# Reordering of the survey loop's per-step work on the Vector, Scalar and Tensor engines

A Trainium2 kernel in raw Bass, reviewed for correctness before it was run.

## The reference

~~~python
import numpy as np
import jax
import jax.numpy as jnp
def _softmax(x, axis=-1):
    return jax.nn.softmax(x, axis=axis)
def _gelu(x):
    return jax.nn.gelu(x, approximate=True)
def _silu(x):
    return jax.nn.silu(x)
def _sigmoid(x):
    return jax.nn.sigmoid(x)
def _layernorm(x, axis=-1, eps=1e-05):
    m = jnp.mean(x, axis=axis, keepdims=True)
    v = jnp.var(x, axis=axis, keepdims=True)
    return (x - m) / jnp.sqrt(v + eps)
def _scatter_add(tgt, idx, src, axis=0):
    return tgt.at[idx].add(src)
def _segment_sum(src, seg, n):
    return jax.ops.segment_sum(src, seg, n)
kernel_name = 'mk_adj_preln_d2_adj_r2_6a01e2'
def setup_inputs(seed: int=0):
    np.random.seed(seed)
    _w = jnp.asarray
    def _rec_inputs():
        import jax
        import jax.numpy as jnp
        _gk = jax.random.key(seed)
        x = -0.0005207 + 1.001 * jax.random.normal(jax.random.fold_in(_gk, 1), (8192, 128), jnp.float32)
        _a = jax.random.bernoulli(jax.random.fold_in(_gk, 2), 0.000488281, (8192, 8192))
        _a = jnp.logical_or(_a, jnp.swapaxes(_a, -1, -2))
        _a = jnp.logical_or(_a, jnp.eye(8192, dtype=bool))
        adj = _a.astype(jnp.int32)
        return (x, adj)
    x, adj = _rec_inputs()
    def _L0_gnn_setup():
        import jax, jax.numpy as jnp
        import numpy as np
        ALPHA = 0.2
        NEG_INF = -9000000000000000.0
        key = jax.random.key(seed)
        k1, k2, k3, k4 = jax.random.split(key, 4)
        N, F_in, F_out = (4096, 128, 128)
        x = jax.random.normal(k1, (N, F_in), dtype=jnp.float32)
        adj = jax.random.randint(k2, (N, N), 0, 2, dtype=jnp.int32)
        W = jax.random.normal(k3, (F_in, F_out), dtype=jnp.float32) * (1.0 / np.sqrt(F_in))
        a = jax.random.normal(k4, (2 * F_out, 1), dtype=jnp.float32) * 0.05
        return {'x': x, 'adj': adj, 'W': W, 'a': a}
    _L0_gnn_all = _L0_gnn_setup()
    _L0_gnn_in = {k: v for k, v in _L0_gnn_all.items() if k in ('W', 'a')}
    del _L0_gnn_all
    def _L1_gnn_setup():
        import math
        import jax, jax.numpy as jnp
        import numpy as np
        N = 4096
        F_IN = 128
        F_OUT = 128
        key = jax.random.key(seed)
        ks = jax.random.split(key, 9)
        s = 1.0 / math.sqrt(F_IN)
        return {'x': jax.random.normal(ks[0], (N, F_IN), dtype=jnp.float32), 'adj': jax.random.randint(ks[1], (N, N), 0, 2, dtype=jnp.int32), 'Wq': jax.random.uniform(ks[2], (F_OUT, F_IN), jnp.float32, -s, s), 'bq': jax.random.uniform(ks[3], (F_OUT,), jnp.float32, -s, s), 'Wk': jax.random.uniform(ks[4], (F_OUT, F_IN), jnp.float32, -s, s), 'bk': jax.random.uniform(ks[5], (F_OUT,), jnp.float32, -s, s), 'Wv': jax.random.uniform(ks[6], (F_OUT, F_IN), jnp.float32, -s, s), 'bv': jax.random.uniform(ks[7], (F_OUT,), jnp.float32, -s, s)}
    _L1_gnn_all = _L1_gnn_setup()
    _L1_gnn_in = {k: v for k, v in _L1_gnn_all.items() if k in ('Wq', 'bq', 'Wk', 'bk', 'Wv', 'bv')}
    del _L1_gnn_all
    return {'x': x, 'adj': adj, 'L0_gnn_W': _L0_gnn_in['W'], 'L0_gnn_a': _L0_gnn_in['a'], 'L1_gnn_Wq': _L1_gnn_in['Wq'], 'L1_gnn_bq': _L1_gnn_in['bq'], 'L1_gnn_Wk': _L1_gnn_in['Wk'], 'L1_gnn_bk': _L1_gnn_in['bk'], 'L1_gnn_Wv': _L1_gnn_in['Wv'], 'L1_gnn_bv': _L1_gnn_in['bv']}
def reference(x, adj, L0_gnn_W, L0_gnn_a, L1_gnn_Wq, L1_gnn_bq, L1_gnn_Wk, L1_gnn_bk, L1_gnn_Wv, L1_gnn_bv):
    import jax
    import jax.numpy as jnp
    def _L0_gnn_ref(x, adj, W, a):
        import jax, jax.numpy as jnp
        import numpy as np
        ALPHA = 0.2
        NEG_INF = -9000000000000000.0
        h = x @ W
        F_out = h.shape[1]
        a1 = a[:F_out, 0]
        a2 = a[F_out:, 0]
        s1 = h @ a1
        s2 = h @ a2
        e = jax.nn.leaky_relu(s1[:, None] + s2[None, :], negative_slope=ALPHA)
        scores = jnp.where(adj > 0, e, NEG_INF)
        attention = jax.nn.softmax(scores, axis=1)
        h_prime = attention @ h
        return jax.nn.elu(h_prime)
    def _L1_gnn_ref(x, adj, Wq, bq, Wk, bk, Wv, bv):
        import math
        import jax, jax.numpy as jnp
        import numpy as np
        N = 4096
        F_IN = 128
        F_OUT = 128
        q = x @ Wq.T + bq
        k = x @ Wk.T + bk
        v = x @ Wv.T + bv
        d = q.shape[-1]
        scores = q @ k.T / jnp.sqrt(jnp.asarray(d, q.dtype))
        neg = jnp.asarray(-9000000000000000.0, scores.dtype)
        scores = jnp.where(adj > 0, scores, neg)
        attention = jax.nn.softmax(scores, axis=-1)
        att = attention @ v
        return jax.nn.elu(att)
    h = jnp.maximum(_layernorm(x, axis=-1), 0.0)
    x = x + _L0_gnn_ref(h, adj, L0_gnn_W, L0_gnn_a)
    h = jnp.maximum(_layernorm(x, axis=-1), 0.0)
    x = x + _L1_gnn_ref(h, adj, L1_gnn_Wq, L1_gnn_bq, L1_gnn_Wk, L1_gnn_bk, L1_gnn_Wv, L1_gnn_bv)
    return x
_drawn_inputs = setup_inputs
def setup_inputs(seed=0):
    import zlib
    import numpy as np
    out = dict(_drawn_inputs(seed))
    spreads = {}
    factors = {'L1_gnn_Wq': 4.857, 'L1_gnn_bq': 8.0, 'L1_gnn_Wk': 4.468, 'L1_gnn_bk': 8.0}
    for name, (base, spread) in spreads.items():
        noise = np.random.default_rng([zlib.crc32(name.encode()), seed]).standard_normal(out[name].shape)
        drawn = base * np.exp(spread * noise) if base else spread * noise
        out[name] = jnp.asarray(drawn.astype(out[name].dtype))
    for name, factor in factors.items():
        out[name] = (out[name] * factor).astype(out[name].dtype)
    return out
~~~

## The kernel before

This version passed the check below.

Parts that the change does not touch are left out, as marked.

~~~python
from contextlib import ExitStack
import concourse.bass as bass
from concourse import mybir
P = 128
F32 = mybir.dt.float32
F16 = mybir.dt.float16
BF16 = mybir.dt.bfloat16
I32 = mybir.dt.int32
U32 = mybir.dt.uint32
U16 = mybir.dt.uint16
ALU = mybir.AluOpType
ACT = mybir.ActivationFunctionType
AX = mybir.AxisListType
NEG = -9000000000000000.0
ALPHA = 0.2
EPS = 1e-05
SEGS = 16
PLACE = 64
PARTS = 8
WORDS = 8 * PARTS
DEPTH = 3
ROUND = 1.5 * 2 ** 29
SLOTS = 24
REGULAR = 6
OVER = SLOTS - REGULAR
OWN = 1 + REGULAR
CHUNKS = 3
ROWS = OWN + CHUNKS
QCOLS = CHUNKS * 128
GROUP = 4
QUARTERS = 4
WIDTH = 132
LISTED = 129
DEALT = 155
def two_layer_graph_attention(nc, x, adj, W, a, Wq, bq, Wk, bk, Wv, bv, out):
    N, D = x.shape
    assert D == P and N == SEGS * 512
    T = N // P
    G = T // GROUP
    SCALE = float(D) ** -0.5
    DE = D + 1
    QUARTER = N // QUARTERS
# ... lines 43 to 45 left out
    table0 = nc.dram_tensor("table0", [N + 1, WIDTH], F32, kind="Internal").ap()
    table1 = nc.dram_tensor("table1", [N + 1, D], F32, kind="Internal").ap()
    with ExitStack() as ctx:
        ARENA = 53000
        arena = ctx.enter_context(nc.sbuf_tensor("arena", [P, ARENA], F32))
        psum = ctx.enter_context(nc.psum_tensor("psum", [P, 8, 512], F32))
        sem = lambda name: ctx.enter_context(nc.semaphore(name))
# ... lines 53 to 70 left out
        X = place([T, D])
# ... lines 72 to 110 left out
        S = place([2, 1 + SLOTS])
# ... lines 112 to 212 left out
        V = [bank(0), bank(1)]
# ... lines 214 to 250 left out
        packed = sem("packed")
        top_done = sem("top_done")
        decoded = sem("decoded")
        second_done = sem("second_done")
# ... lines 255 to 347 left out
        WCH = 512
        WCHUNKS = N // WCH
        PER_QUARTER = max(QUARTER // WCH, 1)
        WTILES = WCH // P
# ... lines 352 to 354 left out
        PICK, LATE, DONE = 3, 6, 7
        PAIRS = T // 2
        UNITS = T // 2
        def live(t, lag):
            return not isinstance(t, int) or 0 <= t - lag < T
        def at_least(eng, what, n):
            if not isinstance(n, int) or n > 0:
                eng.wait_ge(what, n)
# ... lines 363 to 383 left out
        def _(sp):
# ... lines 385 to 399 left out
            def load_group(g):
                for b in range(GROUP):
# ... lines 402 to 411 left out
                    if not isinstance(s, int) or 5 <= s < T + 4:
                        at_least(sp, summed, s - 7)
                        load_self(s - 4, b)
                    if b == 0 and (not isinstance(g, int) or 0 <= g - 4 < G):
# ... lines 416 to 523 left out
        def _(dve):
# ... lines 525 to 542 left out
            DVE_CONSTS = 9 + SEGS
# ... lines 544 to 596 left out
            def keep_rows(i):
                ps = bank(4 + i % 2)[:, 0:2 * (D + 2)].rearrange("p (n d) -> p n d", n=2)
                dve.wait_ge(wh_done, i + 1)
                nc.vector.tensor_copy(self_s1[:, 2 * i:2 * i + 2, 1], ps[:, :, D + 1]).then_inc(s1_kept, 1)
                at_least(dve, table0_in[i % 4], 16 * (i // 4))
                nc.vector.tensor_copy(wh_rows[:, i % 4, :, 0:D + 2], ps).then_inc(wh_kept, 1)
            def extract(t, b, n):
# ... lines 604 to 606 left out
                if n == PARTS - 1:
                    ins.then_inc(top_done, 1)
            DECODE = 11
            def decode(pair, k, tile):
# ... lines 611 to 617 left out
                high = lambda v: v.bitcast(U16).rearrange("p (n w h) -> p n w h", n=2, h=2)[:, :, :, 1]
                dve.wait_ge(top_done, tile + 2)
                done(nc.vector.tensor_scalar(moved[:, :], flat, ROUND, None, ALU.add))
                after(1)
# ... lines 622 to 673 left out
            def split(tile, r, pair):
# ... lines 675 to 678 left out
                nc.vector.tensor_scalar(end_all[:, at], ends_ps, 1.0, None, ALU.mult).then_inc(split_done, 1)
            def mark(v, b, pair):
                dve.wait_ge(split_done, 3 * (pair + 1))
                nc.vector.tensor_scalar(from_end[:, :], iota16[:, :], end_all[:, bass.ds(v, 1)], None, ALU.is_ge)\
# ... lines 683 to 687 left out
            PICK_STEPS = 10
# ... lines 689 to 751 left out
                    nc.vector.scalar_tensor_tensor(out=acc_sb[:, k, 0:width], in0=Gt[:, r, c, 0:width], scalar=p10[:, k, c:c + 1],
                                                   in1=acc_sb[:, k, 0:width], op0=ALU.mult, op1=ALU.add).then_inc(chained, 1)
                else:
                    nc.vector.tensor_scalar(acc_sb[:, k, 0:width], Gt[:, r, 0, 0:width], p10[:, k, 0:1], None, ALU.mult)\
                      .then_inc(chained, 1)
            def add_slots(t, k, r):
                nc.vector.tensor_tensor(slots[:, :, :], Gt[:, r, 0:OWN, 0:DE], cut_k(p10[:, k, 0:OWN], DE), ALU.mult)\
                  .then_inc(chained, 1)
                dve.wait_ge(chained, OWN * T + 2 * t + 1)
                nc.vector.tensor_reduce(acc_sb[:, k, 0:DE], slots.rearrange("p c d -> p d c"), AX.X, ALU.add).then_inc(chained, 1)
            def total(tt, k, width):
                dve.wait_ge(acc_done, tt + 1)
                dve.wait_ge(chained, OWN * (tt + 1) if tt < T else OWN * T + 2 * (tt - T + 1))
                nc.vector.tensor_tensor(acc_sb[:, k, 0:width], acc_ps[k][:, 0:width], acc_sb[:, k, 0:width], ALU.add)\
                  .then_inc(summed, 1)
                dve.wait_ge(summed, tt + 1)
                nc.vector.reciprocal(rinv[:, k, :], acc_sb[:, k, width - 1:width]).then_inc(rinv_done, 1)
            def finish(w, tt, k):
                at = bass.ds(w, 1)
                at_least(dve, x_done, tt - 1)
                dve.wait_ge(post_done, tt + 1)
                nc.vector.scalar_tensor_tensor(out=y[:, k, :], in0=zexp[:, k, :], scalar=1.0, in1=pos[:, k, :],
                                               op0=ALU.min, op1=ALU.add).then_inc(y_done, 1)
                dve.wait_ge(y_done, tt + 1)
                nc.vector.scalar_tensor_tensor(out=X[:, at, :], in0=y[:, k:k + 1, :], scalar=-1.0, in1=X[:, at, :],
                                               op0=ALU.add, op1=ALU.add).then_inc(x_done, 1)
            def measure(w, b):
                dve.wait_ge(x_done, w + 1)
                nc.vector.bn_stats(stats[:, b, :], X[:, bass.ds(w, 1), :]).then_inc(stats_done, 1)
            def moments(g):
                def after(n):
                    dve.wait_ge(moment1, 9 * g + n)
                dve.wait_ge(stats_done, (g + 1) * GROUP)
                nc.vector.tensor_tensor(m_gap[:, :], stats[:, :, 1], stats[:, :, 4], ALU.subtract).then_inc(moment1, 1)
                nc.vector.tensor_tensor(m_sum[:, :], stats[:, :, 1], stats[:, :, 4], ALU.add).then_inc(moment1, 1)
                nc.vector.tensor_tensor(m_sq[:, :], stats[:, :, 2], stats[:, :, 5], ALU.add).then_inc(moment1, 1)
                after(1)
                nc.vector.scalar_tensor_tensor(out=m_gap[:, :], in0=m_gap[:, :], scalar=0.25, in1=m_gap[:, :],
                                               op0=ALU.mult, op1=ALU.mult).then_inc(moment1, 1)
                after(4)
                nc.vector.scalar_tensor_tensor(out=m_var[:, :], in0=m_sq[:, :], scalar=1.0 / D, in1=m_gap[:, :],
                                               op0=ALU.mult, op1=ALU.add).then_inc(moment1, 1)
            def polish(g):
                def after(n):
                    dve.wait_ge(moment1, 9 * g + n)
                dve.wait_ge(root_done, 2 * g + 2)
                nc.vector.tensor_tensor(m_sq[:, :], m_root[:, :], m_root[:, :], ALU.mult).then_inc(moment1, 1)
                after(6)
                nc.vector.scalar_tensor_tensor(out=m_sq[:, :], in0=m_var[:, :], scalar=EPS, in1=m_sq[:, :],
                                               op0=ALU.add, op1=ALU.mult).then_inc(moment1, 1)
                after(7)
                nc.vector.tensor_scalar(m_sq[:, :], m_sq[:, :], -0.5, 1.5, ALU.mult, ALU.add).then_inc(moment1, 1)
                after(8)
                at_least(dve, stage_done, g * GROUP)
                nc.vector.tensor_tensor(m_rstd[:, :], m_root[:, :], m_sq[:, :], ALU.mult).then_inc(moment1, 1)
                after(9)
                nc.vector.scalar_tensor_tensor(out=m_shift[:, :], in0=m_sum[:, :], scalar=-0.5, in1=m_rstd[:, :],
                                               op0=ALU.mult, op1=ALU.mult).then_inc(shift_done, 1)
            def survey(g):
                for b in range(GROUP):
                    t = g * GROUP + b
                    u, v, w = t - LATE, t - PICK, t - DONE
                    if b % 2 and live(t, 3):
                        split(t - 3, (t - 3) % GROUP, (t - 3) // 2)
                    if live(t, -1):
                        at_least(dve, packed, t)
                        hide_diag(t + 1, (b + 1) % 2)
                    if live(t, LATE):
                        score0(u, u % 2, u % GROUP, u // GROUP + 1)
                    if live(t, DONE):
                        weigh(w, w % 2, w % GROUP)
                    if live(t, PICK):
                        mark(v, v % GROUP, v // 2)
                    for n in range(PARTS):
                        if n < OWN and live(t, DONE):
                            add_slot(w, w % 2, w % GROUP, n, D + 3)
                        if live(t, 0):
                            extract(t, b, n)
                    if live(t, LATE):
                        maxima(u, u % 2, u % GROUP)
                    if live(t, DONE):
                        total(w, w % 2, D + 3)
                    if t < 3:
                        for i in range(12 * t, min(12 * t + 12, UNITS)):
                            keep_turned(i)
                            if i:
                                keep_rows(i - 1)
                        if t == 2:
                            keep_rows(UNITS - 1)
                    if live(t, 1):
                        pair = (t - 1) // 2
                        if b % 2:
                            decode(pair, pair % 2, t - 1)
                        list_tile(t - 1, pair)
                        if b % 2 == 0:
                            count(t - 2, (t - 2) % GROUP, pair)
                    if live(t, PICK):
                        pick(v, v % GROUP)
                    if live(t, DONE):
                        finish(w, w, w % 2)
                        measure(w, w % GROUP)
                    if live(t, LATE):
                        below(u, u % 2)
                    if b == 3 and 0 <= g - 2 < G:
                        polish(g - 2)
                    if b == 2 and 0 <= g - 2 < G:
                        moments(g - 2)
                    if t == T + 3:
                        judge()
                    if t == T + 5:
                        dve.wait_ge(bad_summed, 1)
                        nc.vector.tensor_scalar(flag[0:1, :], bad_ps, 0.5, None, ALU.is_gt).then_inc(flag_done, 1)
            def judge():
                dve.wait_ge(mask_done, QUARTERS * T)
                dve.wait_ge(split_done, 3 * PAIRS)
                nc.vector.tensor_reduce(sums[:, :], sum_all[:, :, :], AX.X, ALU.add).then_inc(bad_done, 1)
                nc.vector.tensor_tensor(counts[:, :], count_all[:, :], self_s1[:, :, 0], ALU.add).then_inc(bad_done, 1)
                nc.vector.tensor_scalar(is_over[:, :], end_all[:, :], float(QCOLS), None, ALU.is_gt).then_inc(bad_done, 1)
                dve.wait_ge(bad_done, 2)
                nc.vector.tensor_tensor(sums[:, :], sums[:, :], counts[:, :], ALU.not_equal).then_inc(bad_done, 1)
                nc.vector.tensor_scalar(is_bare[:, :], counts[:, :], 1.0, None, ALU.is_lt).then_inc(bad_done, 1)
                dve.wait_ge(bad_done, 5)
                nc.vector.tensor_reduce(bad[:, 0:1], sums[:, :], AX.X, ALU.max).then_inc(bad_done, 1)
                nc.vector.tensor_reduce(bad[:, 1:2], is_over[:, :], AX.X, ALU.max).then_inc(bad_done, 1)
                nc.vector.tensor_reduce(bad[:, 2:3], is_bare[:, :], AX.X, ALU.max).then_inc(bad_done, 1)
                dve.wait_ge(bad_done, 8)
                nc.vector.tensor_reduce(bad_row[:, :], bad[:, :], AX.X, ALU.max).then_inc(bad_done, 1)
            unrolled(survey, 19)
            dve.wait_ge(flag_done, 1)
            whole = dve.value_load(flag[0:1, 0:1], min_val=0, max_val=1)
            with dve.If(whole > 0):
                def moments(nth):
                    with dve.Fori(0, T) as i:
                        dve.sem_inc(in_step, 1)
                        nc.vector.bn_stats(stats_w[:, bass.ds(i, 1), :], X[:, bass.ds(i, 1), :]).then_inc(w_stats_done, 1)
                    dve.wait_ge(w_stats_done, nth * T)
                    nc.vector.tensor_tensor(gap_w[:, :], stats_w[:, :, 1], stats_w[:, :, 4], ALU.subtract).then_inc(w_gap_done, 1)
                    nc.vector.tensor_tensor(mean_w[:, :], stats_w[:, :, 1], stats_w[:, :, 4], ALU.add).then_inc(w_mean_done, 1)
                    nc.vector.tensor_tensor(var_w[:, :], stats_w[:, :, 2], stats_w[:, :, 5], ALU.add).then_inc(w_var_done, 1)
                    dve.wait_ge(w_gap_done, 2 * nth - 1)
                    nc.vector.scalar_tensor_tensor(out=gap_w[:, :], in0=gap_w[:, :], scalar=0.25, in1=gap_w[:, :],
                                                   op0=ALU.mult, op1=ALU.mult).then_inc(w_gap_done, 1)
# ... lines 894 to 992 left out
                            publish(t + 1, (b + 1) % GROUP)
                        if live(t, 3):
                            weigh(T + t - 3, m, back)
                        if live(t, 1):
                            keep_u(t - 1, (b - 1) % GROUP)
                        if live(t, 2):
                            score1(t - 2, r, k, G + g + (b - 2) // GROUP + 1)
                        if live(t, 3):
                            add_slots(t - 3, m, back)
                        if live(t, 2):
                            maxima(T + t - 2, k, r)
                        if live(t, 3):
                            total(T + t - 3, m, DE)
                        if live(t, 0):
                            prepare(t, b)
                        if live(t, 2):
                            below(T + t - 2, k)
                        if live(t, 4):
                            finish(t - 4, T + t - 4, k)
                nc.vector.tensor_scalar(scaled_bias[:, :], mix_bias[:, 1, :], SCALE, None, ALU.mult).then_inc(dve_consts, 1)
                dve.wait_ge(dve_consts, DVE_CONSTS + 3)
                publish(0, 0)
                unrolled(attend, G + 1)
        @block.scalar
        def _(act):
            flat = adj.rearrange("n m -> (n m)")
            act.dma_start(diag[:, :], flat[0:N * N:N + 1].rearrange("(t p) -> p t", p=P),
                          allow_slow_non_contiguous=True).then_inc(diag_in, 16)
            act.preload_act_table_set("natural_log_exp_and_others")
            act.wait_ge(pool_consts, 15)
            def read_quarter(tile, k, q, nth):
                act.wait_ge(adj_in[k][q], 16 * nth)
                nc.scalar.activation(mask[:, k, q * QUARTER:(q + 1) * QUARTER], adj_sb[:, k, q, :], ACT.Relu,
                                     accum_out=sum_all[:, bass.ds(tile, 1), q:q + 1].rearrange("p o c -> p (o c)"))\
                  .then_inc(mask_done, 1)
            def start_rows(i):
                at_least(act, h_turned, i - 1)
                for n in range(2):
                    m = 2 * i + n
                    nc.scalar.activation(h_rows[:, i % 2, n, :], X[:, m, :], ACT.Relu, bias=shift[:, m:m + 1],
                                         scale=rstd[:, m:m + 1]).then_inc(h_done, 1)
            for q in range(QUARTERS):
                read_quarter(0, 0, q, 1)
            act.wait_ge(moment0, 5)
            nc.scalar.activation(sd[:, :], var[:, :], ACT.Ln, bias=eps[:, 0:1]).then_inc(root0_done, 1)
            act.wait_ge(root0_done, 1)
            nc.scalar.activation(sd[:, :], sd[:, :], ACT.Exp, scale=-0.5).then_inc(root0_done, 1)
            read_quarter(1, 1, 0, 1)
            act.wait_ge(shift0_done, 1)
            def post(tt, k, src):
                act.wait_ge(rinv_done, tt + 1)
                nc.scalar.activation(pos[:, k, :], src, ACT.Relu, scale=rinv[:, k, :])
                nc.scalar.activation(zexp[:, k, :], src, ACT.Exp, scale=rinv[:, k, :]).then_inc(post_done, 1)
            def prob_rows(tt, k):
                act.wait_ge(max_done, tt + 1)
                nc.scalar.activation(p10[:, k, 0:OWN], S[:, k, 0:OWN], ACT.Exp, bias=neg_max[:, k, :]).then_inc(p_done, 1)
            def prob_over(tt, k):
                act.wait_ge(gap_done, tt + 1)
                nc.scalar.activation(p10[:, k, OWN:ROWS], gap[:, k, :], ACT.Exp).then_inc(p_done, 1)
            def survey(g):
                for b in range(GROUP):
                    t = g * GROUP + b
                    u, v, w = t - LATE, t - PICK, t - DONE
                    def quarter(q):
                        m = t + 2 if q == 0 else t + 1
                        if m < T:
                            if q == 0:
                                act.wait_ge(packed, m - 1)
                            read_quarter(m, m % 2, q, m // 2 + 1)
                    if live(t, DONE):
                        prob_over(w, w % 2)
                    quarter(1)
                    quarter(2)
                    if live(t, PICK):
                        act.wait_ge(deal_done, v + 1)
                        nc.scalar.activation(owned_list[:, v % GROUP, :, :], deal_ps[v % 2], ACT.Identity).then_inc(owned_done, 1)
                    if live(t, LATE):
                        prob_rows(u, u % 2)
                    if live(t, DONE):
                        post(w, w % 2, acc_sb[:, w % 2, 0:D])
                    quarter(3)
                    if t < 3:
                        for i in range(12 * t, min(12 * t + 12, UNITS)):
                            start_rows(i)
                    if b == 3 and 0 <= g - 2 < G:
                        act.wait_ge(moment1, 9 * (g - 2) + 5)
                        nc.scalar.activation(m_root[:, :], m_var[:, :], ACT.Ln, bias=eps[:, 0:1]).then_inc(root_done, 1)
                        act.wait_ge(root_done, 2 * (g - 2) + 1)
                        nc.scalar.activation(m_root[:, :], m_root[:, :], ACT.Exp, scale=-0.5).then_inc(root_done, 1)
                    if b < 2 and 0 <= g - 3 < G:
                        if b == 0:
                            act.wait_ge(shift_done, g - 2)
                            at_least(act, table1_in, 16 * (g - 3))
                        for n in (2 * b, 2 * b + 1):
                            nc.scalar.activation(stage[:, n:n + 1, :], X[:, bass.ds((g - 3) * GROUP + n, 1), :], ACT.Relu,
                                                 bias=m_shift[:, n:n + 1], scale=m_rstd[:, n:n + 1]).then_inc(stage_done, 1)
                    quarter(0)
            unrolled(survey, 19)
            act.wait_ge(flag_done, 1)
            whole = act.value_load(flag[0:1, 0:1], min_val=0, max_val=1)
            with act.If(whole > 0):
                def rows_h(m, to, signal):
                    nc.scalar.activation(to, X[:, bass.ds(m, 1), :], ACT.Relu, bias=shift_w[:, bass.ds(m, 1)],
                                         scale=rstd_w[:, bass.ds(m, 1)]).then_inc(signal, 1)
                for layer in range(2):
                    base = layer * T
                    def freed(i, layer=layer):
                        act.wait_ge(w_h_kept, i + layer * WCHUNKS)
                        act.wait_ge(w_h_turned, i + layer * WCHUNKS)
                    act.wait_ge(w_var_done, 2 * layer + 2)
                    nc.scalar.activation(sd_w[:, :], var_w[:, :], ACT.Sqrt, bias=eps[:, 0:1]).then_inc(w_sd_done, 1)
                    act.wait_ge(w_shift_done, layer + 1)
                    def stage_group(g, first, last):
                        if layer or not first:
                            freed(g)
                        for b in range(GROUP):
                            rows_h(g * GROUP + b, wstage[:, b:b + 1, :], w_h_done)
                    groups(act, stage_group)
                    with act.Fori(0, T) as i:
                        t = i + base
                        act.wait_ge(w_u_done, t + 1)
                        nc.scalar.activation(wUT[:, :], bank(6)[:, 0:P], ACT.Identity, bias=mix_col[:, layer:layer + 1])\
                          .then_inc(w_ut_done, 1)
                        act.wait_ge(w_cbias_done, t + 1)
                        for c in range(WCHUNKS):
                            act.wait_ge(w_s_done, WCHUNKS * t + c + 1)
                            nc.scalar.activation(wS[:, c * WCH:(c + 1) * WCH], wpsS[c % 2], ACT.Identity,
                                                 bias=wcbias[:, 0:1], scale=1.0 if layer == 0 else SCALE).then_inc(w_s_moved, 1)
                        act.wait_ge(w_nmax_done, t + 1)
                        nc.scalar.activation(wS[:, :], wS[:, :], ACT.Exp, bias=wnmax[:, 0:1], accum_out=wrsum[:, 0:1])\
                          .then_inc(w_exp_done, 1)
                        for c in range(WCHUNKS):
                            act.wait_ge(w_p_turned, WCHUNKS * t + c + 1)
                            if c >= 2:
                                act.wait_ge(w_pt_used, WCHUNKS * t + c - 1)
                            nc.scalar.activation(wPT[:, c % 2, :], wpsT[c % 2], ACT.Identity).then_inc(w_pt_done, 1)
                        act.wait_ge(w_zneg_done, t + 1)
                        nc.scalar.activation(wzexp[:, :], wzneg[:, :], ACT.Exp).then_inc(w_zexp_done, 1)
            with act.Else():
                def attend(g):
                    for b in range(GROUP):
                        t = g * GROUP + b
                        k = b % 2
                        if live(t, 4):
                            act.wait_ge(rinv_done, T + t - 3)
                            nc.scalar.activation(accn[:, k, :], acc_sb[:, k, 0:D], ACT.Identity, scale=rinv[:, k, :])\
                              .then_inc(accn_done, 1)
                        if live(t, 1):
                            act.wait_ge(own_done, t)
                            nc.scalar.activation(owned[:, (b - 1) % GROUP, :, :], own_ps[(b - 1) % 2], ACT.Identity)\
# ... lines 1143 to 1159 left out
        def _(pe):
# ... lines 1161 to 1165 left out
            pe.wait_ge(w_turned_sb, 1)
            nc.tensor.matmul(bank(3)[:, 0:1], wT[:, 0, :], a1_c, start=True, stop=True)
            nc.tensor.matmul(bank(3)[:, 1:2], wT[:, 0, :], a2_c, start=True, stop=True)
            nc.tensor.matmul(bank(3)[:, 2:3], wk_sb, bq_c, start=True, stop=True)
            nc.tensor.matmul(bank(3)[:, 128:256], spread[:, 1, :], wT[:, 0, :], start=True, stop=True)
            nc.tensor.matmul(bank(3)[:, 256:384], ones[0:1, 0:P], bvrow[0:1, :], start=True, stop=True)
            nc.tensor.matmul(bank(4)[:, 0:DE], wq_sb, wk_bk[:, :], start=True, stop=True)
            nc.tensor.matmul(bank(5)[:, 0:DE], spread[:, 0, :], wk_bk[:, :], start=True, stop=True).then_inc(mixed, 1)
            pe.wait_ge(dve_consts, 9 + SEGS)
            def pack(tile, k, segments):
                for s in segments:
                    if s % 4 == 0:
                        pe.wait_ge(mask_done, QUARTERS * tile + s // 4 + 1)
                    nc.tensor.matmul(V[k], shifted[:, s, :], mask[:, k, s * 512:(s + 1) * 512], start=(s == 0), stop=False)
            def pack_end(tile, k, n, seg):
                pe.wait_ge(off_done, tile + 1)
                hide = shifted[:, seg, :] if isinstance(seg, int) else \
                    shifted[:, bass.ds(seg, 1), :].rearrange("p o d -> p (o d)")
                nc.tensor.matmul(V[k][:, n * P:(n + 1) * P], hide, off_diag[:, k, :], start=False, stop=False)
                nc.tensor.matmul(V[k], ones16[0:1, :], place16[0:1, :], start=False, stop=True).then_inc(packed, 1)
            pack(0, 0, range(SEGS))
            pack_end(0, 0, 0, 0)
            pe.wait_ge(mixed_sb, 12)
            def turn_rows(i):
                at_least(pe, hT_done, i - 1)
                pe.wait_ge(h_done, 2 * i + 2)
                for n in range(2):
                    last = nc.tensor.transpose(bank(2 + i % 2)[:, n * P:(n + 1) * P],
                                               h_rows[:, i % 2, n, :], ident[:, :])
                last.then_inc(h_turned, 1)
            def project_rows(i):
                pe.wait_ge(hT_done, i + 1)
                at_least(pe, wh_kept, i - 1)
                for n in range(2):
                    last = nc.tensor.matmul(bank(4 + i % 2)[:, n * (D + 2):(n + 1) * (D + 2)], hT[:, i % 2, n * P:(n + 1) * P],
                                            ww[:, :], start=True, stop=True)
                last.then_inc(wh_done, 1)
            def scatter(tt, k, r):
                pe.wait_ge(slot_e_done, tt + 1)
                pe.wait_ge(owned_done, tt + 1)
                for c in range(CHUNKS):
                    last = nc.tensor.matmul(by_slot_ps[k], owned[:, r, c, :], slot_e[:, k, c, :], start=(c == 0),
                                            stop=(c == CHUNKS - 1))
                last.then_inc(scattered, 1)
            def spread_max(tt, k, r):
                pe.wait_ge(max_done, tt + 1)
                for c in range(CHUNKS):
                    last = nc.tensor.matmul(max_ps[k][:, c:c + 1], mine[:, r, c * P:(c + 1) * P], neg_max[:, k, :],
                                            start=True, stop=True)
                last.then_inc(max_spread, 1)
            def sum_up(tt, k, r, width):
                pe.wait_ge(weighted_done, tt + 1)
                for c in range(CHUNKS):
                    last = nc.tensor.matmul(acc_ps[k][:, 0:width], weighted[:, c, :], Gt[:, r, OWN + c, 0:width],
                                            start=(c == 0), stop=(c == CHUNKS - 1))
                last.then_inc(acc_done, 1)
            def survey(g):
                for b in range(GROUP):
                    t = g * GROUP + b
                    u, v, w = t - LATE, t - PICK, t - DONE
                    if live(t, LATE):
                        scatter(u, u % 2, u % GROUP)
                    if live(t, PICK):
                        pe.wait_ge(mine_done, v + 1)
                        at_least(pe, owned_done, v - 1)
                        for c in range(CHUNKS):
                            last = nc.tensor.matmul(deal_ps[v % 2][:, c, :], mine[:, v % GROUP, c * P:(c + 1) * P],
                                                    dealt[:, v % GROUP, :], start=True, stop=True)
                        last.then_inc(deal_done, 1)
                    if live(t, DONE):
                        at_least(pe, summed, w - 1)
                        sum_up(w, w % 2, w % GROUP, D + 3)
                    if live(t, -1):
                        at_least(pe, top_done, t)
                        pack(t + 1, (b + 1) % 2, range(0, 8))
                    if live(t, LATE):
                        spread_max(u, u % 2, u % GROUP)
                    if live(t, -1):
                        pack(t + 1, (b + 1) % 2, range(8, SEGS))
                        pack_end(t + 1, (b + 1) % 2, (b + 1) % GROUP, g + (b + 1) // GROUP)
                    if t < 3:
                        for i in range(12 * t, min(12 * t + 12, UNITS)):
                            turn_rows(i)
                            if i:
                                project_rows(i - 1)
                        if t == 2:
                            project_rows(UNITS - 1)
                    if b % 2 == 0 and live(t, 2):
                        pe.wait_ge(count_done, 3 * (t // 2))
                        nc.tensor.matmul(ends_ps, upto[:, :], over16[:, :], start=True, stop=True).then_inc(ends_done, 1)
                    if t == T + 4:
                        pe.wait_ge(bad_done, 9)
                        nc.tensor.matmul(bank(7)[:, 104:105], ones[:, 0:P], bad_row[:, :], start=True, stop=True)\
                          .then_inc(bad_summed, 1)
            unrolled(survey, 19)
            pe.wait_ge(flag_done, 1)
            whole = pe.value_load(flag[0:1, 0:1], min_val=0, max_val=1)
            with pe.If(whole > 0):
                for layer in range(2):
                    base = layer * T
                    def turn_chunk(i, first):
                        pe.wait_ge(w_h_done, (i + 1) * WTILES + base)
                        if layer or not first:
                            pe.wait_ge(w_ht_done, i + layer * WCHUNKS)
                        for n in range(WTILES):
                            last = nc.tensor.transpose(wpsT[0][:, n * P:(n + 1) * P], wstage[:, n, :], ident[:, :])
                        last.then_inc(w_h_turned, 1)
                    counted(pe, WCHUNKS, turn_chunk)
                    pe.wait_ge(w_ht_done, (layer + 1) * WCHUNKS)
                    pe.wait_ge(w_h_kept, (layer + 1) * WCHUNKS)
                    with pe.Fori(0, T) as i:
                        t = i + base
                        pe.wait_ge(w_rows_done, t + 1)
                        nc.tensor.matmul(bank(6)[:, 0:P], mix[:, layer, 0:D], wrows[:, :], start=True, stop=True)
                        nc.tensor.matmul(bank(7)[:, 0:1], wrows[:, :], mix[:, layer, D:DE], start=True, stop=True)\
                          .then_inc(w_u_done, 1)
                        pe.wait_ge(w_ut_done, t + 1)
                        for c in range(WCHUNKS):
                            if c >= 2:
                                pe.wait_ge(w_s_moved, WCHUNKS * t + c - 1)
                            nc.tensor.matmul(wpsS[c % 2], wUT[:, :], wHT[:, c * WCH:(c + 1) * WCH], start=True, stop=True)\
                              .then_inc(w_s_done, 1)
                        pe.wait_ge(w_exp_done, t + 1)
                        def weigh(c):
                            pe.wait_ge(w_pt_done, WCHUNKS * t + c + 1)
                            for n in range(WTILES):
                                last = nc.tensor.matmul(bank(4)[:, 0:P], wH[:, c * WTILES + n, :],
                                                        wPT[:, c % 2, n * P:(n + 1) * P], start=(c == 0 and n == 0),
                                                        stop=(c == WCHUNKS - 1 and n == WTILES - 1))
                            last.then_inc(w_pt_used, 1)
                        for c in range(WCHUNKS):
                            if c >= 2:
                                pe.wait_ge(w_pt_done, WCHUNKS * t + c - 1)
                            for n in range(WTILES):
                                at = c * WCH + n * P
                                last = nc.tensor.transpose(wpsT[c % 2][:, n * P:(n + 1) * P], wS[:, at:at + P], ident[:, :])
                            last.then_inc(w_p_turned, 1)
                            if c >= 1:
                                weigh(c - 1)
                        weigh(WCHUNKS - 1)
                        pe.wait_ge(w_pt_used, WCHUNKS * t + WCHUNKS)
                        pe.sem_inc(w_a_done, 1)
                        pe.wait_ge(w_at_done, t + 1)
                        nc.tensor.matmul(bank(5)[:, 0:D], wAT[:, :], proj[:, layer, :], start=True, stop=True)\
                          .then_inc(w_o_done, 1)
            with pe.Else():
                def attend(g):
                    for b in range(GROUP):
                        t = g * GROUP + b
                        r, k = (b - 2) % GROUP, b % 2
                        if live(t, 3):
                            at_least(pe, post_done, T + t - 4)
                            sum_up(T + t - 3, (b - 3) % 2, (b - 3) % GROUP, DE)
                        if live(t, 4):
# ... lines 1320 to 1330 left out
                        if live(t, 0):
                            pe.wait_ge(self_in[b], 16 * (G + g + 1))
                            at_least(pe, u_kept, t)
                            nc.tensor.transpose(h_col_ps, Gt[:, b, 0, 0:D], ident[:, :]).then_inc(h_col_done, 1)
                        if live(t, 2):
# ... lines 1336 to 1346 left out
_INS = ['x', 'adj', 'L0_gnn_W', 'L0_gnn_a', 'L1_gnn_Wq', 'L1_gnn_bq', 'L1_gnn_Wk', 'L1_gnn_bk', 'L1_gnn_Wv', 'L1_gnn_bv']
_OUTS = [((8192, 128), 'float32')]
def kernel(**inputs):
# ... lines 1350 to 1355 left out
    for name in _INS:
        a = _np.ascontiguousarray(inputs[name])
        arrays[f"in_{name}_dram"] = a
        args.append(nc.dram_tensor(f"in_{name}_dram", a.shape, _mybir.dt.from_np(a.dtype), kind="ExternalInput").ap())
    for i, (shape, dtype) in enumerate(_OUTS):
        dt = _mybir.dt.from_np(_np.dtype(dtype))
        args.append(nc.dram_tensor(f"out_{i}_dram", shape, dt, kind="ExternalOutput").ap())
# ... lines 1363 to 1366 left out
~~~

## The change

The change shortens the per-step critical path of the pipelined survey loop without touching any arithmetic. The Vector engine issues `mark` for the tile being picked before `weigh` for the tile being finished, so the deal matmuls can start sooner. The Scalar engine reads mask quarters 1 and 3 ahead of the exponentials that wait on other engines. The Tensor engine packs the first half of the next tile before it sums the finished tile, so it does not idle while waiting for `weighted_done`.

~~~diff
--- before.py
+++ after.py
@@ -817,12 +817,12 @@
                         at_least(dve, packed, t)
                         hide_diag(t + 1, (b + 1) % 2)
                     if live(t, LATE):
                         score0(u, u % 2, u % GROUP, u // GROUP + 1)
+                    if live(t, PICK):
+                        mark(v, v % GROUP, v // 2)
                     if live(t, DONE):
                         weigh(w, w % 2, w % GROUP)
-                    if live(t, PICK):
-                        mark(v, v % GROUP, v // 2)
                     for n in range(PARTS):
                         if n < OWN and live(t, DONE):
                             add_slot(w, w % 2, w % GROUP, n, D + 3)
                         if live(t, 0):
@@ -1058,20 +1058,20 @@
                         if m < T:
                             if q == 0:
                                 act.wait_ge(packed, m - 1)
                             read_quarter(m, m % 2, q, m // 2 + 1)
+                    quarter(1)
                     if live(t, DONE):
                         prob_over(w, w % 2)
-                    quarter(1)
                     quarter(2)
                     if live(t, PICK):
                         act.wait_ge(deal_done, v + 1)
                         nc.scalar.activation(owned_list[:, v % GROUP, :, :], deal_ps[v % 2], ACT.Identity).then_inc(owned_done, 1)
+                    quarter(3)
                     if live(t, LATE):
                         prob_rows(u, u % 2)
                     if live(t, DONE):
                         post(w, w % 2, acc_sb[:, w % 2, 0:D])
-                    quarter(3)
                     if t < 3:
                         for i in range(12 * t, min(12 * t + 12, UNITS)):
                             start_rows(i)
                     if b == 3 and 0 <= g - 2 < G:
@@ -1231,14 +1231,14 @@
                         for c in range(CHUNKS):
                             last = nc.tensor.matmul(deal_ps[v % 2][:, c, :], mine[:, v % GROUP, c * P:(c + 1) * P],
                                                     dealt[:, v % GROUP, :], start=True, stop=True)
                         last.then_inc(deal_done, 1)
+                    if live(t, -1):
+                        at_least(pe, top_done, t)
+                        pack(t + 1, (b + 1) % 2, range(0, 8))
                     if live(t, DONE):
                         at_least(pe, summed, w - 1)
                         sum_up(w, w % 2, w % GROUP, D + 3)
-                    if live(t, -1):
-                        at_least(pe, top_done, t)
-                        pack(t + 1, (b + 1) % 2, range(0, 8))
                     if live(t, LATE):
                         spread_max(u, u % 2, u % GROUP)
                     if live(t, -1):
                         pack(t + 1, (b + 1) % 2, range(8, SEGS))
~~~

## The check

The check is the build for the chip, then a run in the instruction-level simulator with its race detector on. The run must end, and the outputs must be finite and agree with the reference within bounds. The ways it can end:

A. it passes
B. a data race: two accesses to the same memory (SBUF, PSUM or DRAM) that nothing orders, a PSUM bank conflict among them
C. a semaphore race: a wait that different increments can meet, or an increment or clear that is not ordered with a wait and can change what the wait sees
D. deadlock or hang: instructions wait on each other for ever, whether the build finds the cycle, the simulator stops, or the run times out
E. NaN or inf turns up in an output or on the way
F. wrong values: finite, but they differ from the reference by more than the check allows
G. a read of memory that was never written or still holds another tile's data, or an access out of bounds
H. the build refuses the kernel: no space, an operand or instruction that the hardware rules do not allow, or a check of the builder such as low-precision accumulation
I. the chip stops the program with an error

## The review, before the run

At step t the lags are LATE u=t-6, PICK v=t-3 and DONE w=t-7. Only program order moves; no wait or increment is edited. The danger is therefore a dependency that program order alone had been carrying.

**Tensor engine, `pack(t+1, …, range(0, 8))` before `sum_up(w)`.**
- `pack` writes V[(t+1)%2], a whole bank (0 or 1). Its last reader is `extract(t-1)`, covered by `at_least(pe, top_done, t)`.
- For t<7 no `sum_up` runs, and the old kernel already relied on that wait alone.
- Mask quarters 0 and 1 are covered by `mask_done` at 4(t+1)+1 and 4(t+1)+2.
- `sum_up` keeps its place relative to scatter, deal and `spread_max`, so the other banks see the same order. Safe.

**Scalar engine.**
- The quarters are still issued 1, 2, 3, 0, so `mask_done` counts the same events.
- The mask slot is freed by `act.wait_ge(packed, m - 1)` in the previous step's `quarter(0)`.
- `prob_over(w)` still precedes `prob_rows(u)`, so `p_done` counts in the same order. Safe.

**Deadlock.**
- `quarter(1)` needs only the adjacency load of tile t+1. If iteration s of the SP loop loads tile s before its `summed` wait, that load sits behind `summed >= t-7`, which is tile t-8, summed at Vector step t-1.
- `quarter(3)` also waits behind `deal_done`, which needs `mark(v)`, now earlier.
- `sum_up` sits behind `top_done >= t` and quarter 1, neither of which needs `sum_up(w)`.
- No cycle is found, though the SP load lines are not shown.

**`mine` ring of 4.** `mark(v)` overwrites tile t-7's slot, last read by `spread_max(t-7)` at step t-1. `below(t-7)` must consume that result on the Vector engine at step t-1, before `mark`. Safe.

**`owned_list` ring of 4, the place that deserves the least trust.**
- The Scalar engine writes `owned_list[:, v % GROUP, :, :]` at step t after `act.wait_ge(deal_done, v + 1)`.
- `weigh(w, w % 2, w % GROUP)` builds `weighted[:, c, :]`, the list-entry-by-row stationary operand of `sum_up`. Its body is not shown. That operand must be the ownership matrix scaled by `p10[:, k, OWN:ROWS]`, and the ownership matrix is the only thing left for the third argument to index.
- `scatter` reads `owned[:, r, c, :]` under `owned_done`, which the `owned_list` activation raises. `owned` is therefore almost certainly the first 128 of the DEALT=155 columns.
- v - w = 4 = GROUP, so both name the same slot in the same step. At t=7, `weigh(0)` reads slot 0 while the Scalar engine refills slot 0 for tile 4.

In the old order the chain was `weigh(w)`, then `mark(v)` on the Vector queue, `mine_done`, deal(v), `deal_done`, then the activation. Vector program order put the read before the write. With `mark(v)` first, `mine_done` says nothing about `weigh(w)`.

Other edges that might replace it:
- The deal's remaining wait is `owned_done >= v-1`, a Scalar event.
- `scatter(u)` waits on `slot_e_done` from `score0(u)`, which precedes `weigh`.
- The previous `sum_up` waited for `weigh(t-8)` only.
- `prob_over(w)` waits on `gap_done` from `below(w)` at step t-1.
- `p_done` runs from Scalar to Vector, the wrong direction.
- SP's `summed` reaches only tile t-8.
- `act.wait_ge(rinv_done, …)` for w comes after the write.

Nothing orders the pair for t=7 to 66, which is 60 trips. As the Trainium skill's architecture overview says, engines run in parallel and only semaphores order them. `quarter(2)`, a 2048-column activation, sits between `prob_over` and the write. `weigh` therefore probably finishes first and the values may well be right. That is timing, not an order, and a race detector should reject it.

**Numerics, shapes, dtypes, uninitialised reads.** No operand, shape or initialisation changes.

Chances: A 0.11, B 0.80, C 0.01, D 0.04, E 0.005, F 0.02, G 0.01, H 0.003, I 0.002.

Forecast: B

## The result

The version failed with a data race.

~~~text
RaceCondition: Single-core race (core 0)
WRITE(arena) without proper synchronization with prior op READ(arena) which is DVE instruction #434, but this WRITE is only synchronized with DVE instructions through #433.
Prior Instruction I-5299 : DVE TensorTensor wait:S[owned_done]>=1 out=[dt.float32@arena_set+21324:[[53000, 128], [1, 384]]] in=[dt.float32@arena_set+14184:[[53000, 128], [155, 3], [1, 128]], dt.float32@arena_set+22165:[[53000, 128], [1, 3], [0, 128]]] op=AluOpType.mult  update:S[weighted_done]++1
Current Instruction I-14908 : ACT Activation wait:S[deal_done]>=5 out=[dt.float32@arena_set+14184:[[53000, 128], [1, 465]]] in=[dt.float32@psum_set+1024:[[4096, 128], [1, 465]], 0, 1, 0] func=ActivationFunctionType.Identity  update:S[owned_done]++1
~~~

## The repair

A later version passed the same check. Against the failing version:

~~~diff
--- before.py
+++ after.py
@@ -1059,18 +1059,19 @@
                             if q == 0:
                                 act.wait_ge(packed, m - 1)
                             read_quarter(m, m % 2, q, m // 2 + 1)
                     quarter(1)
                     if live(t, DONE):
                         prob_over(w, w % 2)
                     quarter(2)
                     if live(t, PICK):
                         act.wait_ge(deal_done, v + 1)
+                        at_least(act, weighted_done, v - 3)
                         nc.scalar.activation(owned_list[:, v % GROUP, :, :], deal_ps[v % 2], ACT.Identity).then_inc(owned_done, 1)
                     quarter(3)
                     if live(t, LATE):
                         prob_rows(u, u % 2)
                     if live(t, DONE):
                         post(w, w % 2, acc_sb[:, w % 2, 0:D])
                     if t < 3:
                         for i in range(12 * t, min(12 * t + 12, UNITS)):
                             start_rows(i)
~~~

## Why

**The fault.** The failing version moved `mark(v, v % GROUP, v // 2)` ahead of `weigh(w, w % 2, w % GROUP)` on the Vector engine. The old order had carried a write-after-read dependency on the `owned_list` ring that no semaphore stated.

The ring has GROUP = 4 slots. At step t the Scalar engine fills slot v % 4 with v = t-3, in `nc.scalar.activation(owned_list[:, v % GROUP, :, :], deal_ps[v % 2], ACT.Identity)`. At the same step `weigh` reads slot w % 4 with w = t-7. Since v - w = 4, both name the same slot.

**The trip in the message.** The Scalar instruction waits for `S[deal_done]>=5`. The code waits for `v + 1`, so v = 4 and t = 7. It writes 465 = 3 x 155 elements from arena offset 14184, which is slot 0 for tile 4.

The Vector TensorTensor waits for `S[owned_done]>=1` and raises `weighted_done`, as `weigh(0)` would. It reads three blocks of 128, with stride 155, from the same offset 14184.

**What ordered them before.**
1. `weigh(w)` was issued on the Vector queue.
2. `mark(v)` followed it there.
3. The Tensor engine waited with `pe.wait_ge(mine_done, v + 1)` and ran the deal matmuls, which raise `deal_done`.
4. The Scalar engine waited with `act.wait_ge(deal_done, v + 1)` and wrote.

A wait on `mark(v)` therefore also covered `weigh(w)`. After the move, `weigh(w)` comes directly after `mark(v)`, so the chain ends one instruction too early. The message reads that way: the write is synchronized through Vector #433, and the read is #434. The body of `mark` is only partly printed, so that it raises `mine_done` and that #433 is its last instruction are inferred from the order of the calls and from the message.

No other wait closes the gap. `prob_over(w)` waits on `gap_done`, taken to come from `below(w)` one step earlier, whose body is not printed. `post(w)` waits for `rinv_done`, which does lie after `weigh(w)`, but it is issued after the write. The same pair occurs for t = 7 to 66; the checker reported t = 7.

**The repair.** One line does it: `at_least(act, weighted_done, v - 3)`, placed before the activation. `weighted_done` rises once per tile, as `pe.wait_ge(weighted_done, tt + 1)` in `sum_up` implies. With v - 3 = w + 1, the write now waits until `weigh(w)` has completed. For v = 4 that is `weighted_done >= 1`, the very increment carried by the Vector instruction in the message. For v up to 3 the helper emits no wait, and none is needed, because each slot is being filled for the first time.

This is a cure and not a way to quiet the check: the wait is on the reader's own completion. It adds no cycle. `prob_over(w)` precedes the new wait on the Scalar queue, and `prob_rows(w)` ran one step earlier. The later version passed.

The repair keeps `mark` ahead of `weigh`, so the early deal survives.

**What has nothing to do with it.** The moved `quarter(1)` and `quarter(3)`, and the Tensor engine's `pack` ahead of `sum_up`, are all still in place in the version that passed.

**Not settled.** No run shows whether the values would have come out wrong. Moving `mark` back behind `weigh` should also remove the race; that was not run.

## On a chip

It could do harm: if the Scalar engine wins, `weigh` scales part or all of the ownership matrix of tile w+4 in place of tile w's, and the sums are wrong with no error raised. The Trainium skill's architecture page calls unsynchronised concurrent access to the same memory a real hazard between engines; how often the write would win is not shown by any run.

## The review in hindsight

The review was right in both letter and place. The deciding step was "v - w = 4 = GROUP, so both name the same slot in the same step", followed by the trace of the old chain through `mine_done` and `deal_done` and the remark that with `mark(v)` first, "`mine_done` says nothing about `weigh(w)`". It then went through a list of other edges that might replace that chain before concluding that none ordered the pair.

Its guess that `weigh` reads the slot's ownership matrix, the first 128 of the 155 columns, agrees with the message's access pattern `[155, 3], [1, 128]`, and its first trip, t = 7, with `S[deal_done]>=5`. The parts it closed as safe, the moved quarters and the earlier `pack`, remain in the version that passed. The evidence shows no flaw in the argument; its hope that the values may well be right was neither confirmed nor refuted, since the result shows the race and no output values.

## What to carry to other kernels

When calls are swapped within one engine's queue, ask of each later signal which earlier instructions it covered only because they stood before it. Here a wait on `mark` had also covered `weigh`, and that cover went when the two changed places. For a ring, find every reader of the tile that a write displaces, one ring length earlier, and check what orders each of them before the write; a wait on the reader's own completion semaphore states that order directly. Such a wait does not rest on where the reader stands among the other instructions of its queue, as long as the increments it counts keep their order; check too that it closes no cycle.
